# A change to a kernel

A Trainium2 kernel in raw Bass. Each change is traced through the code before it is run; then its result is given, and at the end why.

## The inputs

From the reference program:

~~~python
kernel_name = 'mk_hybrid_d1_jaxref_r8_d2a28d'
~~~

The reference program's inputs, by name, type and shape:

~~~text
L0_attn_a_x: float32 [32, 256, 128]
L0_attn_a_W_qkv: float32 [384, 128]
L0_attn_a_b_qkv: float32 [384]
L0_attn_a_W_out: float32 [128, 128]
L0_attn_a_b_out: float32 [128]
L0_attn_b_Wq: float32 [128, 128]
L0_attn_b_Wk: float32 [128, 128]
L0_attn_b_Wv: float32 [128, 128]
L0_attn_b_Wp: float32 [128, 128]
L0_attn_b_pos_emb_k: float32 [256, 8]
L0_ffn_gate_w: float32 [32, 128]
L0_ffn_gate_bias: float32 [32]
L0_ffn_w_gate: float32 [32, 64, 128]
L0_ffn_w_up: float32 [32, 64, 128]
L0_ffn_w_down: float32 [32, 128, 64]
L0_ffn_sh_gate: float32 [128, 128]
L0_ffn_sh_up: float32 [128, 128]
L0_ffn_sh_down: float32 [128, 128]
~~~

## The kernel

This version passes the check below. Parts that the changes do not touch are left out, as marked.

~~~python
import concourse.bass as bass
from concourse import mybir
from contextlib import ExitStack
BATCH, T, D = 32, 256, 128
P = 128
HALVES = T // P
H = 16
HD = D // H
TOPK = int(T * 0.3)
NE, NI = 32, 64
EB = NE * NI // P
NBLK = EB + 1
NG, GSZ = 8, NE // 8
REL = 128
PAD32 = 32
CH = H // 4
J = 8
A = T // J
HG = 8
VW = HD + 1
EPS = 1e-5
SCALE_A = float(D) ** -0.5
SCALE_B = float(HD) ** -0.5
ROUTED_SCALE = 2.5
GONE = -3.0e38
GONE_BELOW = -2.9e38
class Own:
    def __init__(self, eng, sem):
        self.eng, self.sem, self.n = eng, sem, 0
    def mark(self, ins):
        ins.then_inc(self.sem, 1)
        self.n += 1
        return self.n
    def need(self, n):
        self.eng.wait_ge(self.sem, n)
    def link(self, ins):
        self.need(self.mark(ins))
# ... lines 38 to 43 left out
def build(nc, x, W_qkv, b_qkv, W_out, b_out, Wq, Wk, Wv, Wp, pos, gate_w, gate_bias,
# ... lines 45 to 49 left out
    AX = mybir.AxisListType.X
    ctx = ExitStack()
    with ctx:
        def sb(name, shape, dt=f32):
            return ctx.enter_context(nc.sbuf_tensor(name, shape, dt))
        def sem(name):
            return ctx.enter_context(nc.semaphore(name))
        bank = [ctx.enter_context(nc.psum_tensor(f"bank{i}", [P, 512], f32)) for i in range(8)]
        misc = bank[6:8]
        xres = sb("xres", [P, BATCH * HALVES, D])
        ident = sb("ident", [P, P])
# ... lines 61 to 87 left out
        xn = sb("xn", [P, HALVES, D])
        xT = sb("xT", [P, T])
        mx = sb("mx", [P, HALVES, 8])
# ... lines 91 to 97 stand in the diff
        oT = sb("oT", [P, T])
        sctx = ctx.enter_context(ExitStack())
        def sb_setup(name, shape):
            return sctx.enter_context(nc.sbuf_tensor(name, shape, f32))
        stage = sb_setup("stage", [P, 3, EB, P])
# ... lines 103 to 127 left out
        with nc.Block() as block:
            @block.sync
            def _(sp):
# ... lines 131 to 188 left out
            def _(dve):
# ... lines 190 to 215 left out
                mid = T - J + (J - 1) - REL
# ... lines 217 to 219 left out
                tail = 2 * T + J - mid - 2 * REL
# ... lines 221 to 242 left out
        def sems(tag, names):
            return {n: sem(f"{tag}_{n}") for n in names.split()}
        sctx.close()
        GT = 16
        GROUPS = BATCH * 2
        NB4 = 4
# ... lines 249 to 254 stand in the diff
        q4 = ab("q4", [P, 2, CH, T])
        k4 = ab("k4", [P, 2, CH, T])
        vaug4 = ab("vaug4", [P, 2, HALVES, H, PAD32])
        SS = ab("SS", [P, NB4, GT, T])
        xTc = ab("xTc", [P, T])
        xsum = ab("xsum", [P, 2])
        ktok = ab("ktok", [P, HALVES, D])
        qtok = ab("qtok", [P, HALVES, D])
        qnat = ab("qnat", [P, T])
        gram = ab("gram", [P, D])
        prod = ab("prod", [P, HALVES * H, HD])
        sig = ab("sig", [P, 2, H, HALVES])
        var = ab("var", [P, HALVES * H])
# ... lines 268 to 274 stand in the diff
        shift = ab("shift", [P, GT])
        hi_t = ab("hi_t", [P, 2, GT])
        kk = ab("kk", [P, 2, GT])
# ... lines 278 to 290 stand in the diff
        ring = ab("ring", [P, 4, HALVES, T])
        bnat = ab("bnat", [P, 1])
        bq = ab("bq", [1, D])
        ones128 = ab("ones128", [P, 1])
# ... lines 295 to 301 stand in the diff
        o_all = O[:, 0:HALVES * H * VW].rearrange("p (n w) -> p n w", w=VW)
        def runs(t, lag=0, n=GROUPS):
            return not isinstance(t, int) or 0 <= t - lag < n
        def wait(eng, sm, v):
# ... lines 306 to 313 stand in the diff
            if not isinstance(b, int):
                return b * len(order) + first - sum(max(lag, 0) for lag in order.values()) + list(order).index(what)
            n = first
# ... lines 317 to 322 left out
        def signs(t, what, tiles=GT):
# ... lines 324 to 326 left out
            for c in range(t + 1):
                for o, lag in SIGNS.items():
                    if c == t and o == what:
                        return n + tiles
                    n += GT * (0 <= c - lag < GROUPS)
        def m0_before(b, what):
# ... lines 333 to 338 stand in the diff
            for u in range(4):
                step(u, 0, u)
            with eng.Fori(*BODY) as i:
                for u in range(4):
# ... lines 343 to 349 stand in the diff
            def _(pool):
                own = Own(pool, s["pown"])
                pool.memset(half_p[:, :], 0.5)
                pool.memset(ones128[:, :], 1.0)
                pool.memset(mask_bd[:, :, :], 1.0).then_inc(s["ini"], 1)
                pool.wait_ge(s["ini"], 1)
                pool.affine_select(out=mask_bd[:, :, :], in_=mask_bd[:, :, :], compare_op=ALU.is_ge, fill=0.0, base=0,
                                   pattern=[[-HD, H], [0, HD]], channel_multiplier=1).then_inc(s["ini"], 1)
                pool.iota(iota[:, :, :], [[0, GT], [1, 15]], base=1, channel_multiplier=0,
                          allow_small_or_imprecise_dtypes=True)
                pool.wait_ge(s["ini"], 2)
                pool.affine_select(out=mask_bd[:, :, :], in_=mask_bd[:, :, :], compare_op=ALU.is_ge, fill=0.0, base=HD - 1,
                                   pattern=[[HD, H], [0, HD]], channel_multiplier=-1).then_inc(s["ini"], 1)
                def front(b):
# ... lines 364 to 366 left out
                def guess(b, par):
# ... lines 368 to 372 left out
                    pool.sem_inc(s["u0"], 2)
# ... lines 374 to 376 left out
                def step(t, b, u):
                    par, even = u // 2 % 2, u % 2 == 0
                    bb = t // 2 if isinstance(t, int) else b
                    ahead = not isinstance(bb, int) or 0 <= bb < BATCH - 1
                    def move(k, done, prev, out):
                        wait(pool, s["signs"], signs(t, ("c1", "c2")[k]))
                        kp = kap[:, par, 8 * (u % 2):8 * (u % 2) + 8, :].rearrange("p h i -> p (h i)")
                        pool.sem_inc(s["pgate"], 1)
                        own.link(pool.tensor_scalar(shift[:, :], acc[:, k, u, :], float(T - 2 * TARGET), -0.5 * GAIN[k], ALU.add, ALU.mult))
# ... lines 386 to 404 stand in the diff
            @block.sync
            def _(sp):
                sp.dma_start(bnat[:, :], b_qkv[0:D].rearrange("(n a) -> n a", a=1), allow_slow_non_contiguous=True).then_inc(s["inid"], 16)
                sp.dma_start(bq[:, :], b_qkv[0:D].rearrange("(a n) -> a n", a=1)).then_inc(s["inid"], 16)
                sp.wait_ge(s["inid"], 32)
            @block.tensor
            def _(pe):
                pe.wait_ge(s["ini"], 3)
                pe.wait_ge(s["inid"], 32)
                def use0(n):
                    wait(pe, s["m0c"], n)
                def use1(n):
                    wait(pe, s["m1c"], n)
                def turn_x(b, n):
# ... lines 419 to 422 left out
                    last.then_inc(s["m0"], 1)
# ... lines 424 to 437 left out
                    nc.tensor.matmul(M0[:, 0:T], wqT_a[:, :], xT[:, :], start=True, stop=True).then_inc(s["m0"], 1)
                def k_rows(n):
# ... lines 440 to 443 left out
                def q_rows(n):
# ... lines 445 to 449 left out
                def moments(n):
# ... lines 451 to 454 left out
                def spreads(n):
# ... lines 456 to 463 left out
                wait(pe, s["m0c"], 6)
                for n, f in enumerate((k_rows, q_rows, moments, spreads)):
                    f(n)
                def scores(t, h, u):
                    g = 8 * (u % 2) + h
                    par = u // 2 % 2
                    wait(pe, s["evac"], GT * t + (-2, 0)[h] if h < 2 else GT * t + 2 * h - 4)
# ... lines 471 to 475 left out
                scores(0, 0, 0)
                scores(0, 1, 0)
                def step(t, b, u):
# ... lines 479 to 503 stand in the diff
                        wait(pe, s["oc"], t - 2)
                        use1(m1_before(bb, "n0" if even else "n1"))
                        for i in range(HALVES):
                            for c in range(2):
# ... lines 508 to 514 stand in the diff
                        last.then_inc(s["m0"], 1)
                    def project_o():
                        wait(pe, s["m0c"], m0_before(bb, "oT") + 1)
                        use1(m1_before(bb, "y"))
                        for i in range(HALVES):
                            nc.tensor.matmul(M1[:, i * P:(i + 1) * P], oT[:, i * P:(i + 1) * P], woT[:, :], start=True, stop=False)
                            last = nc.tensor.matmul(M1[:, i * P:(i + 1) * P], ones1[:, :], bo[:, :], start=False, stop=True)
                        last.then_inc(s["m1"], 1)
                    tail = runs(bb, 2, BATCH)
# ... lines 524 to 565 stand in the diff
                own = Own(act, s["aown"])
                act.wait_ge(s["inid"], 32)
                def take_x(n):
                    wait(act, s["m0"], n + 1)
                    own.link(nc.scalar.activation(xT[:, :], M0[:, 0:T], ACT.Copy, accum_out=xsum[:, 0:1]))
                    own.link(nc.scalar.mul(xsum[:, 1:2], xsum[:, 0:1], -1.0 / T))
                    nc.scalar.activation(xTc[:, :], xT[:, :], ACT.Identity, bias=xsum[:, 1:2]).then_inc(s["m0c"], 1)
                def take_q(m, par, n):
                    wait(act, s["m0"], n + 1)
                    for j in range(2):
                        c = 2 * (m % 2) + j
                        if m < 2:
                            last = nc.scalar.activation(q4[:, par, c, :], M0[:, j * T:(j + 1) * T], ACT.Identity, bias=bqk[:, 0, c:c + 1])
# ... lines 579 to 588 stand in the diff
                take_x(0)
                for m in range(4):
# ... lines 591 to 603 stand in the diff
                    front = not isinstance(bb, int) or 0 <= bb < BATCH - 1
                    def count(tt, k, uu, bias, ready, done, part=range(GT)):
                        if part[0] == 0:
                            wait(act, s[ready], tt + 1)
                        for c in part:
# ... lines 609 to 652 stand in the diff
            @block.vector
# ... lines 654 to 659 stand in the diff
                dve.wait_ge(s["ini"], 3)
                def statistics(b):
# ... lines 662 to 671 left out
                def normed(b):
                    dve.wait_ge(s["rstd"], b + 1)
                    for h in range(HALVES):
                        n = V.tensor_scalar(xn[:, h, :], xrow(b, h), mv[:, h, 0:1], rstd[:, h:h + 1], ALU.subtract, ALU.mult)
                    n.then_inc(s["xn"], 1)
                def take_k(n):
                    wait(dve, s["m1"], n + 1)
                    V.tensor_copy(ktok[:, :, :].rearrange("p i d -> p (i d)"), M1[:, 0:T]).then_inc(s["m1c"], 1)
                def take_qr(n):
                    wait(dve, s["m1"], n + 1)
                    V.tensor_copy(qtok[:, :, :].rearrange("p i d -> p (i d)"), M1[:, 0:T]).then_inc(s["m1c"], 1)
                def take_g(n):
                    wait(dve, s["m1"], n + 1)
                    V.tensor_tensor(gram[:, :], M1[:, 0:P], mask_bd[:, :, :].rearrange("p h d -> p (h d)"), ALU.mult).then_inc(s["m1c"], 1)
                def take_mom(b, n):
                    wait(dve, s["m1"], n + 1)
                    wait(dve, s["m1c"], n - 1)
                    V.tensor_tensor(prod[:, :, :].rearrange("p n d -> p (n d)"), M1[:, 0:T], qtok[:, :, :].rearrange("p i d -> p (i d)"),
                                    ALU.mult).then_inc(s["m1c"], 1)
# ... lines 691 to 699 left out
                def step(t, b, u):
                    par, even = u // 2 % 2, u % 2 == 0
                    bb = t // 2 if isinstance(t, int) else b
                    front = not isinstance(bb, int) or 0 <= bb < BATCH - 1
                    tail = runs(bb, 2, BATCH)
                    z1 = (u + 3) % 4
                    z2 = (u + 2) % 4
# ... lines 707 to 712 stand in the diff
                            V.tensor_scalar(SS[:, (u + 1) % 4, c, :], S[h % 3][:, i * T:(i + 1) * T], 1.0, -3.0e38, ALU.mult, ALU.max,
# ... lines 714 to 742 stand in the diff
                        sums = M1[:, :].rearrange("p (i h w) -> p i h w", i=HALVES, h=8)
                        own.link(V.reciprocal(rinv8[:, :, :], sums[:, :, :, HD]))
                        q = 8 * ((u + 1) % 2)
                        V.tensor_tensor(onrm[:, :, :].rearrange("p i (h d) -> p i h d", d=HD)[:, :, q:q + 8, :], sums[:, :, :, 0:HD],
                                        rinv8[:, :, :].unsqueeze(3).to_broadcast([P, HALVES, 8, HD]), ALU.mult).then_inc(s["m1c"], 1)
                        wait(dve, s["m1c"], n1 + 1)
                        dve.sem_inc(s["on"], 1)
                    def check_flags():
                        n1 = m1_before(bb, "f0" if even else "f1")
                        wait(dve, s["m1"], n1 + 1)
                        V.tensor_copy(flags[:, 0:GT], M1[0:1, 0:GT]).then_inc(s["m1c"], 1)
                        wait(dve, s["m1c"], n1 + 1)
# ... lines 755 to 816 stand in the diff
                def redo(dve, V, z):
                    slow = Own(dve, s["slow"])
                    any_failed = dve.value_load(flags[0:1, GT:GT + 1], min_val=0, max_val=P)
                    with dve.If(any_failed > 0):
                        for c in range(GT):
                            failed = dve.value_load(flags[0:1, c:c + 1], min_val=0, max_val=P)
                            with dve.If(failed > 0):
# ... lines 824 to 826 left out
                                for r in range(TOPK // 8 + 1):
                                    slow.link(V.max(mx[:, 0, :], src if r == 0 else w))
# ... lines 829 to 837 stand in the diff
        NBUF = 4
        def xrow(b, h):
# ... lines 840 to 842 left out
        def wait(eng, sm, v):
            if not (isinstance(v, int) and v <= 0):
                eng.wait_ge(sm, v)
        def experts(tag):
# ... lines 847 to 872 left out
            M = bank[3]
# ... lines 874 to 893 left out
            with nc.Block() as block:
                @block.gpsimd
                def _(pool):
# ... lines 897 to 1026 left out
                def _(dve):
# ... lines 1028 to 1031 left out
                        dve.sem_inc(s["gate"], 1)
# ... lines 1033 to 1038 left out
                    def normed(b):
                        dve.wait_ge(s["rstd"], b + 1)
                        for h in range(HALVES):
                            n = V.tensor_scalar(xn[:, h, :], xrow(b, h), mv[:, h, 0:1], rstd[:, h:h + 1], ALU.subtract, ALU.mult)
                        n.then_inc(s["xn"], 1)
# ... lines 1044 to 1131 left out
                    dve.wait_ge(s["yused"], BATCH)
# ... lines 1133 to 1135 left out
        def bb_(name, shape):
            return bctx.enter_context(nc.sbuf_tensor(name, shape, f32))
# ... lines 1138 to 1143 left out
        q1 = bb_("q1", [P, A, HG, J])
# ... lines 1145 to 1147 left out
        qTb = bb_("qTb", [P, 2, J, A])
        kTb = bb_("kTb", [P, 2, T])
        probb = bb_("probb", [P, 4, 2, T])
# ... lines 1151 to 1157 stand in the diff
        PT = bank[4:6]
        O, M = bank[6], bank[7]
        LOADS = 16 * KEYS
# ... lines 1161 to 1164 left out
        WEIGH = {0: (1, 0), 1: (1, 4), 4: (0, 0), 5: (0, 4)}
# ... lines 1166 to 1186 left out
        with nc.Block() as block:
            @block.gpsimd
            def _(pool):
# ... lines 1190 to 1213 left out
            def _(sp):
# ... lines 1215 to 1268 left out
                def weigh(b, par, g, k):
                    if k == 0:
                        pe.wait_ge(s["pt"], UNITS * b + 8 * g + 8)
                        wait(pe, s["oc"], 2 * b + g)
                    hh, t = k // 2, k % 2
                    for c in range(4):
                        h = 4 * hh + c
                        last = nc.tensor.matmul(O[PAD32 * c:PAD32 * (c + 1), hh * P:(hh + 1) * P],
                                                vpad[:, par, t, h, :], pTb[:, g, t, h, :],
                                                start=(t == 0), stop=(t == HALVES - 1), tile_position=(0, PAD32 * c))
                    if k == 2 * HH - 1:
                        last.then_inc(s["pv"], 1)
# ... lines 1281 to 1286 left out
                def turn_o(b, n):
                    pe.wait_ge(s["on"], 2 * b + 2)
                    wait(pe, s["mc"], n)
                    for i in range(HALVES):
                        last = nc.tensor.transpose(M[:, i * P:(i + 1) * P], onrm[:, i, :], ident[:, :])
                    last.then_inc(s["m"], 1)
                def project_o(n):
                    wait(pe, s["mc"], n)
                    for i in range(HALVES):
                        last = nc.tensor.matmul(M[:, i * P:(i + 1) * P], oT[:, i * P:(i + 1) * P], wpT[:, :], start=True, stop=True)
                    last.then_inc(s["m"], 1)
# ... lines 1298 to 1366 left out
                def exponentials(b, u):
                    act.wait_ge(s["nmax"], UNITS * b + u + 1)
                    wait(act, s["pused"], UNITS * b + u - 3)
                    for i in range(2):
                        last = nc.scalar.activation(probb[:, u % 4, i, :], S[u % 4][:, i * T:(i + 1) * T], ACT.Exp,
                                                    bias=nmx[:, u % 4, i:i + 1], scale=1.0)
                    last.then_inc(s["exp"], 1)
                def copy_pt(b, u):
                    p, hg = u // 2, u % 2
                    g, r = p // PER, p % PER
                    act.wait_ge(s["pused"], UNITS * b + u + 1)
                    if r == 0 and hg == 0:
                        wait(act, s["pv"], 2 * b + (g - 1))
                    nc.scalar.copy(pTb[:, g, :, HG * hg:HG * (hg + 1), 4 * J * r:4 * J * (r + 1)],
                                   PT[u % 2][:, :].rearrange("p (t h r) -> p t h r", t=2, h=HG)).then_inc(s["pt"], 1)
# ... lines 1382 to 1422 left out
                    dve.sem_inc(s["gate"], 1)
# ... lines 1424 to 1429 left out
                def normed(b):
                    dve.wait_ge(s["rstd"], b + 1)
                    for h in range(HALVES):
                        n = V.tensor_scalar(xn[:, h, :], xrow(b, h), mv[:, h, 0:1], rstd[:, h:h + 1], ALU.subtract, ALU.mult)
                    n.then_inc(s["xn"], 1)
# ... lines 1435 to 1447 left out
                    dve.sem_inc(s["on"], 1)
# ... lines 1449 to 1518 left out
~~~

## The check

Each version is built for the chip and then run in the instruction-level simulator with its race detector on. The run must end, and the outputs must be finite and agree with the reference within bounds. A version can fail by a data race, a semaphore race, a deadlock, NaN or inf, wrong values, a read of memory that it has not written, or a refusal by the build. The simulator fills memory that was never written with NaN and refuses most reads of bytes that still belong to an earlier tile. The race detector takes semaphore waits and drains, with what follows from them, as order. Queue order serves between TensorE's matmuls and transposes, except in the row-tile case below; on another engine it does not order a compute instruction's write after an earlier compute instruction's read, whatever the distance. It also counts as data races, when nothing orders them, two engines on one PSUM bank and 32-partition quadrant, reads included; two matmuls from different row tiles of one tiling mode into one bank and quadrant; and two Pool instructions in which different Q7 cores both read or both write the same 16 partitions, the cores being counted from each operand's start partition. A wait on an engine's compute instruction covers its earlier compute instructions. Most reads of SBUF or PSUM bytes last written under another tensor's name are refused, padding included.

## Change 1, to the kernel above

~~~diff
--- before.py
+++ after.py
@@ -91,7 +91,8 @@
         mlast = sb("mlast", [P, HALVES, 8])
         nb = sb("nb", [P, 2, HALVES])
         work = sb("work", [P, HALVES, T])
-        prob = sb("prob", [P, 2, HALVES, T])
+        gone = sb("gone", [P, 4, HALVES, T], bf16)
+        minus = sb("minus", [P, P], bf16)
         pT = sb("pT", [P, 2, HALVES, T])
         rinv = sb("rinv", [P, HALVES * H])
         onrm = sb("onrm", [P, HALVES, D])
@@ -249,6 +250,8 @@
         TARGET = TOPK - 8
         Z0, DENS = 0.626, 0.328
         GAIN = (0.7, 0.5)
+        DOWN = 2.0 ** -12
+        STEEP, FAR, APART = 1.0e15, 1.0e20, 1.0 - 2.0 ** -20
         actx = ctx.enter_context(ExitStack())
         def ab(name, shape, dt=f32):
             return actx.enter_context(nc.sbuf_tensor(name, shape, dt))
@@ -268,7 +271,7 @@
         kap = ab("kap", [P, 2, H, HALVES])
         nt0 = ab("nt0", [P, 2, H, HALVES])
         mxs = ab("mxs", [P, NB4, GT])
-        nbs = ab("nbs", [P, NB4, GT])
+        nmx = ab("nmx", [P, NB4, GT])
         acc = ab("acc", [P, 3, NB4, GT])
         nt = ab("nt", [P, 2, GT])
         tmp = ab("tmp", [P, GT])
@@ -278,13 +281,15 @@
         osum = ab("osum", [P, 2, T])
         rinv8 = ab("rinv8", [P, HALVES, 8])
         zt = ab("zt", [P, 2, T])
-        L = ab("L", [P, GT, 16])
+        vraw = ab("vraw", [P, HALVES * H, HD])
+        L = ab("L", [P, 2, GT, 16])
         iota = ab("iota", [P, GT, 15])
         oh = ab("oh", [P, GT, 15])
-        pick = ab("pick", [P, GT, 15])
+        pick = ab("pick", [P, 2, GT, 15])
         nxt = ab("nxt", [P, GT])
         mid = ab("mid", [P, NB4, GT])
         fine = ab("fine", [P, NB4, GT])
+        cut = ab("cut", [P, NB4, GT])
         fail = ab("fail", [P, GT])
         flags = ab("flags", [1, GT + 1], mybir.dt.int32)
         junk = ab("junk", [P, 2, T], mybir.dt.bfloat16)
@@ -295,7 +300,7 @@
         half_p = ab("half_p", [P, HALVES * H])
         mask_bd = ab("mask_bd", [P, H, HD])
         s = sems("a", "mv rstd xn m0 m0c m1 m1c var sig scores evac signs u0 u1 u2 thr failed flag okay "
-                      "exp p pused pt pv on own aown pown slow oc gate pgate upper ini inid")
+                      "diff out pused pt pv on own aown pown slow oc gate pgate upper vput ini inid")
         S = bank[0:3]
         PT = bank[3:5]
         O = bank[5]
@@ -306,8 +311,8 @@
             if not (isinstance(v, int) and v <= 0):
                 eng.wait_ge(sm, v)
         M0, M1 = misc
-        USES = ({"v": 0, "xT": -1, "oT": 2, "q0": -1, "q1": -1, "k0": -1, "k1": -1, "qn": -1},
-                {"f0": 1, "n0": 2, "y": 2, "f1": 1, "n1": 1, "ktok": -1, "qtok": -1, "gram": -1, "mom": -1})
+        USES = ({"v": 0, "xT": -1, "q0": -1, "q1": -1, "k0": -1, "k1": -1, "qn": -1, "oT": 2},
+                {"f0": 1, "n0": 2, "ktok": -1, "qtok": -1, "f1": 1, "gram": -1, "mom": -1, "n1": 1, "y": 2})
         def before(m, b, what):
             order = USES[m]
             first = sum(lag == -1 for lag in order.values())
@@ -333,6 +338,10 @@
             return before(0, b, what)
         def m1_before(b, what):
             return before(1, b, what)
+        HALF = 4
+        def stage(t, u, h):
+            late = 3 if h < HALF else 2
+            return t - late, (u - late) % 4, (h + HALF) % 8
         BODY = (1, BATCH // 2 - 1)
         def schedule(eng, step):
             step(-1, -1, 3)
@@ -343,7 +352,7 @@
                     step(i * 4 + u, i * 2 + u // 2, u)
             for i in (BODY[1], BODY[1] + 1):
                 for u in range(4):
-                    if 4 * i + u <= GROUPS + 2:
+                    if 4 * i + u <= GROUPS + 3:
                         step(4 * i + u, 2 * i + u // 2, u)
         with nc.Block() as block:
             @block.gpsimd
@@ -386,19 +395,42 @@
                         own.link(pool.tensor_tensor(shift[:, :], shift[:, :], kp, ALU.mult))
                         pool.tensor_tensor(out, prev, shift[:, :], ALU.add).then_inc(s[done], 1)
                         pool.wait_ge(s[done], t + 1)
+                    def differences(lag, heads):
+                        if not runs(t, lag):
+                            return
+                        for h in heads:
+                            wait(pool, s["pused"], 8 * (t - lag) + h - 3)
+                            pool.sem_inc(s["pgate"], 1)
+                            for i in range(HALVES):
+                                c = 2 * h + i
+                                last = pool.tensor_scalar(ring[:, h % 4, i, :], SS[:, (u - lag) % 4, c, :], nmx[:, (u - lag) % 4, c:c + 1], DOWN,
+                                                          ALU.add, ALU.mult)
+                            last.then_inc(s["diff"], 1)
                     if runs(t, 1):
                         wait(pool, s["signs"], signs(t - 1, "c3"))
+                        wait(pool, s["failed"], t - 2)
                         pool.sem_inc(s["pgate"], 1)
                         own.mark(pool.tensor_scalar(hi_t[:, u % 2, :], nt[:, 1, :], -1.0, None, ALU.mult))
                         own.link(pool.tensor_scalar(kk[:, u % 2, :], acc[:, 2, (u + 3) % 4, :], -0.5, float(TOPK - T // 2), ALU.mult, ALU.add))
                         pool.sem_inc(s["upper"], 1)
+                    differences(3, (6, 7))
                     if even and ahead:
                         front(bb + 1)
                     if runs(t):
                         move(0, "u1", nt0[:, par, 8 * (u % 2):8 * (u % 2) + 8, :].rearrange("p h i -> p (h i)"), nt[:, 0, :])
+                    if runs(t, 2):
+                        wait(pool, s["okay"], t - 1)
+                    differences(2, (0, 1, 2))
+                    if runs(t):
                         move(1, "u2", nt[:, 0, :], nt[:, 1, :])
                     if not even and ahead:
                         guess(bb + 1, (par + 1) % 2)
+                    differences(2, (3, 4, 5))
+                    if even and runs(bb, 0, BATCH):
+                        wait(pool, s["m0c"], m0_before(bb, "v") + 1)
+                        wait(pool, s["pv"], 8 * (t - 2))
+                        pool.sem_inc(s["pgate"], 1)
+                        pool.tensor_copy(vaug4[:, par, :, :, 0:HD].rearrange("p t h d -> p (t h) d"), vraw[:, :, :]).then_inc(s["vput"], 1)
                     if u == 3:
                         own.end()
                 schedule(pool, step)
@@ -479,25 +511,32 @@
                     even = u % 2 == 0
                     bb = t // 2 if isinstance(t, int) else b
                     front = not isinstance(bb, int) or 0 <= bb < BATCH - 1
-                    if runs(t, 2):
+                    def judged():
                         wait(pe, s["failed"], t - 1)
                         use1(m1_before(bb, "f0" if even else "f1"))
                         nc.tensor.matmul(M1[0:1, 0:GT], ones128[:, :], fail[:, :], start=True, stop=True).then_inc(s["m1"], 1)
-                    def turn(h):
-                        wait(pe, s["p"], 8 * (t - 2) + h + 1)
+                    def turn(g, h):
+                        if not runs(g):
+                            return
+                        wait(pe, s["diff"], 8 * g + h + 1)
+                        wait(pe, s["out"], 8 * g + h + 1)
+                        wait(pe, s["pt"], 8 * g + h - 1)
                         for i in range(HALVES):
                             for k in range(HALVES):
-                                last = nc.tensor.transpose(PT[h % 2][:, k * T + i * P:k * T + (i + 1) * P],
-                                                           prob[:, h % 2, i, k * P:(k + 1) * P], ident[:, :])
+                                o = PT[h % 2][:, k * T + i * P:k * T + (i + 1) * P]
+                                nc.tensor.matmul(o, ring[:, h % 4, i, k * P:(k + 1) * P], ident[:, :], start=True, stop=False)
+                                last = nc.tensor.matmul(o, gone[:, h % 4, i, k * P:(k + 1) * P], minus[:, :], start=False, stop=True)
                         last.then_inc(s["pused"], 1)
-                    def weigh(h):
-                        g = 8 * (u % 2) + h
-                        wait(pe, s["pt"], 8 * (t - 2) + h + 1)
+                    def weigh(g, v, h):
+                        if not runs(g):
+                            return
+                        wait(pe, s["pt"], 8 * g + h + 1)
                         if h == 0:
-                            wait(pe, s["oc"], t - 2)
+                            wait(pe, s["oc"], g)
+                            pe.wait_ge(s["vput"], bb)
                         for k in range(HALVES):
                             last = nc.tensor.matmul(O[PAD32 * (h % 4):PAD32 * (h % 4 + 1), (h // 4) * T:(h // 4 + 1) * T],
-                                                    vaug4[:, (u // 2 + 1) % 2, k, g, :], pT[:, h % 2, k, :],
+                                                    vaug4[:, v // 2, k, 8 * (v % 2) + h, :], pT[:, h % 2, k, :],
                                                     start=(k == 0), stop=(k == HALVES - 1), tile_position=(0, PAD32 * (h % 4)))
                         last.then_inc(s["pv"], 1)
                     def turn_sums():
@@ -508,7 +547,7 @@
                                 last = nc.tensor.transpose(M1[:, (i * 2 + c) * P:(i * 2 + c + 1) * P], osum[:, c, i * P:(i + 1) * P], ident[:, :])
                         last.then_inc(s["m1"], 1)
                     def turn_o():
-                        pe.wait_ge(s["on"], t - 2)
+                        pe.wait_ge(s["on"], 2 * (bb - 1))
                         use0(m0_before(bb, "oT"))
                         for i in range(HALVES):
                             last = nc.tensor.transpose(M0[:, i * P:(i + 1) * P], onrm[:, i, :], ident[:, :])
@@ -524,42 +563,45 @@
                     for h in range(8):
                         if h + 2 < 8 and runs(t, -1):
                             scores(t + 1, h + 2, u + 1)
-                        if runs(t, 2) and h >= 1:
-                            turn(h - 1)
+                        g, v, hh = stage(t, u, h)
+                        if hh >= 1:
+                            turn(g, hh - 1)
+                        else:
+                            turn(t - 3, 7)
+                            weigh(t - 3, (u + 1) % 4, 6)
                         if even:
                             if h == 0 and runs(bb, 0, BATCH):
                                 values(m0_before(bb, "v"))
                             if h == 2 and front:
                                 turn_x(bb + 1, m0_before(bb, "xT"))
-                            if h == 3 and tail:
-                                turn_o()
-                            if h == 5 and tail:
-                                project_o()
                             if front:
                                 for m in ({4: (0, 1), 5: (2,), 6: (3,)}.get(h, ())):
                                     project(m, m0_before(bb, ("q0", "q1", "k0", "k1")[m]))
                                 if h == 7:
                                     queries(m0_before(bb, "qn"))
-                        elif front and 2 <= h <= 5:
-                            if h == 2:
+                        else:
+                            if h == 0 and tail:
+                                turn_o()
+                            if h == 0 and front:
                                 wait(pe, s["m0c"], m0_before(bb, "qn") + 1)
-                            (k_rows, q_rows, moments, spreads)[h - 2](m1_before(bb, ("ktok", "qtok", "gram", "mom")[h - 2]))
-                        if h == 1 and runs(t, 3):
+                            if h in (0, 1, 3, 4) and front:
+                                m = (0, 1, 3, 4).index(h)
+                                (k_rows, q_rows, moments, spreads)[m](m1_before(bb, ("ktok", "qtok", "gram", "mom")[m]))
+                            if h == 6 and tail:
+                                project_o()
+                        if h == 2 and runs(t, 2):
+                            judged()
+                        if h == 5 and runs(t, 3):
                             turn_sums()
-                        if runs(t, 2) and h >= 2:
-                            weigh(h - 2)
+                        if hh >= 2:
+                            weigh(g, v, hh - 2)
+                        elif hh == 0:
+                            weigh(t - 3, (u + 1) % 4, 7)
                     if even and front:
                         wait(pe, s["m0c"], m0_before(bb, "k1") + 1)
-                    if runs(t, 2):
-                        turn(7)
                     if runs(t, -2):
                         scores(t + 2, 0, u + 2)
-                    if runs(t, 2):
-                        weigh(6)
-                    if runs(t, -2):
                         scores(t + 2, 1, u + 2)
-                    if runs(t, 2):
-                        weigh(7)
                 schedule(pe, step)
             @block.scalar
             def _(act):
@@ -579,10 +621,10 @@
                     if m >= 2:
                         last = nc.scalar.copy(k4[:, par, 2 * (m % 2):2 * (m % 2) + 2, :].rearrange("p c t -> p (c t)"), M0[:, :])
                     last.then_inc(s["m0c"], 1)
-                def take_v(slot, n):
+                def take_v(b, n):
                     wait(act, s["m0"], n + 1)
-                    nc.scalar.copy(vaug4[:, slot, :, :, 0:HD].rearrange("p t h d -> p (t h) d"),
-                                   M0[:, 0:T].rearrange("p (n d) -> p n d", d=HD)).then_inc(s["m0c"], 1)
+                    wait(act, s["vput"], b)
+                    nc.scalar.copy(vraw[:, :, :].rearrange("p n d -> p (n d)"), M0[:, 0:T]).then_inc(s["m0c"], 1)
                 def take_qn(n):
                     wait(act, s["m0"], n + 1)
                     nc.scalar.activation(qnat[:, :], M0[:, 0:T], ACT.Identity, bias=bnat[:, 0:1]).then_inc(s["m0c"], 1)
@@ -591,13 +633,22 @@
                     take_q(m, 0, m + 1)
                 take_qn(5)
                 own.end()
-                def exponentials(t, h, u):
-                    wait(act, s["p"], 8 * (t - 2) + h - 3)
+                def outsiders(g, v, h):
+                    if not runs(g):
+                        return
+                    wait(act, s["pused"], 8 * g + h - 3)
                     for i in range(HALVES):
                         c = 2 * h + i
-                        last = nc.scalar.activation(ring[:, h % 4, i, :], SS[:, (u + 2) % 4, c, :], ACT.Exp,
-                                                    bias=nbs[:, (u + 2) % 4, c:c + 1], scale=SCALE_A)
-                    last.then_inc(s["exp"], 1)
+                        last = nc.scalar.activation(gone[:, h % 4, i, :], SS[:, v, c, :], ACT.Relu,
+                                                    bias=cut[:, v, c:c + 1], scale=-STEEP)
+                    last.then_inc(s["out"], 1)
+                def exponentials(g, h):
+                    if not runs(g):
+                        return
+                    wait(act, s["pused"], 8 * g + h + 1)
+                    wait(act, s["pv"], 8 * g + h - 1)
+                    nc.scalar.activation(pT[:, h % 2, :, :].rearrange("p t i -> p (t i)"), PT[h % 2][:, :], ACT.Exp,
+                                         scale=SCALE_A / DOWN).then_inc(s["pt"], 1)
                 def step(t, b, u):
                     par, even = u // 2 % 2, u % 2 == 0
                     bb = t // 2 if isinstance(t, int) else b
@@ -609,44 +660,42 @@
                             wait(act, s["signs"], signs(t, done, c) - 1)
                             nc.scalar.activation(junk[:, c % 2, :], SS[:, uu % 4, c, :], ACT.Sign, bias=bias(c),
                                                  accum_out=acc[:, k, uu % 4, c:c + 1]).then_inc(s["signs"], 1)
-                    if runs(t, 3):
-                        wait(act, s["pv"], 8 * (t - 2))
-                        nc.scalar.copy(osum[:, :, :].rearrange("p c i -> p (c i)"), O[:, :]).then_inc(s["oc"], 1)
-                    def copy_pt(h):
-                        wait(act, s["pused"], 8 * (t - 2) + h + 1)
-                        wait(act, s["pv"], 8 * (t - 2) + h - 1)
-                        nc.scalar.copy(pT[:, h % 2, :, :].rearrange("p t i -> p (t i)"), PT[h % 2][:, :]).then_inc(s["pt"], 1)
                     PASS = (("u0", "c1", lambda c: nt0[:, par, 8 * (u % 2) + c // 2, c % 2:c % 2 + 1]),
                             ("u1", "c2", lambda c: nt[:, 0, c:c + 1]),
                             ("u2", "c3", lambda c: nt[:, 1, c:c + 1]))
                     CUTS = ((0, 6, 11, 16), (0, 5, 11, 16), (0, 5, 10, 16))
                     for h in range(9):
-                        if h < 8 and h > 0 and runs(t, 2):
-                            exponentials(t, h, u)
+                        g, v, hh = stage(t, u, h)
+                        if h < 8 and h != HALF:
+                            outsiders(g, v, hh)
+                        if h == HALF:
+                            exponentials(t - 3, 7)
+                            if runs(t, 2):
+                                wait(act, s["okay"], t - 1)
+                            outsiders(g, v, 0)
                         if runs(t):
                             k, j = h // 3, h % 3
                             ready, done, bias = PASS[k]
                             if h == 0:
                                 wait(act, s["evac"], GT * t + GT)
                             count(t, k, u, bias, ready, done, range(CUTS[k][j], CUTS[k][j + 1]))
-                        if h == 0 and runs(t, 2):
-                            wait(act, s["okay"], t - 1)
-                            exponentials(t, 0, u)
+                        if h == HALF and runs(t, 3):
+                            wait(act, s["pv"], 8 * (t - 2))
+                            nc.scalar.copy(osum[:, :, :].rearrange("p c i -> p (c i)"), O[:, :]).then_inc(s["oc"], 1)
+                        if h < 8 and h != HALF:
+                            exponentials(g, hh - 1)
                         if h == 0 and even and runs(bb, 0, BATCH):
-                            take_v(par, m0_before(bb, "v"))
-                        if h >= 1 and runs(t, 2):
-                            copy_pt(h - 1)
+                            take_v(bb, m0_before(bb, "v"))
                         if even and front:
                             if h == 2:
                                 take_x(m0_before(bb, "xT"))
-                        if even and h == 3 and runs(bb, 2, BATCH):
-                            wait(act, s["m0"], m0_before(bb, "oT") + 1)
-                            nc.scalar.copy(oT[:, :], M0[:, 0:T]).then_inc(s["m0c"], 1)
-                        if even and front:
                             for m in ({4: (0, 1), 5: (2,), 6: (3,)}.get(h, ())):
                                 take_q(m, (par + 1) % 2, m0_before(bb, ("q0", "q1", "k0", "k1")[m]))
                             if h == 7:
                                 take_qn(m0_before(bb, "qn"))
+                        if not even and h == 1 and runs(bb, 2, BATCH):
+                            wait(act, s["m0"], m0_before(bb, "oT") + 1)
+                            nc.scalar.copy(oT[:, :], M0[:, 0:T]).then_inc(s["m0c"], 1)
                     if u == 3:
                         own.end()
                 schedule(act, step)
@@ -654,6 +703,7 @@
             def _(dve):
                 own = Own(dve, s["own"])
                 V = nc.vector
+                own.link(V.tensor_scalar(minus[:, :], ident[:, :], -1.0, None, ALU.mult))
                 va = vaug4[:, :, :, :, :].rearrange("p a t h w -> p (a t h) w")
                 own.link(V.memset(va, 0.0))
                 own.link(V.memset(va[:, :, HD:VW], 1.0))
@@ -707,6 +757,10 @@
                     def evac(h):
                         if not runs(t, -1):
                             return
+                        if h % HALF == 0 and runs(t, 3):
+                            wait(dve, s["diff"], 8 * (t - 3) + h + HALF)
+                            wait(dve, s["out"], 8 * (t - 3) + h + HALF)
+                            dve.sem_inc(s["gate"], 1)
                         wait(dve, s["scores"], 8 * (t + 1) + h + 1)
                         for i in range(HALVES):
                             c = 2 * h + i
@@ -714,29 +768,59 @@
                                             accum_out=mxs[:, (u + 1) % 4, c:c + 1]).then_inc(s["evac"], 1)
                         if h == 7:
                             wait(dve, s["evac"], GT * (t + 1) + GT)
-                            own.mark(V.tensor_scalar(nbs[:, (u + 1) % 4, :], mxs[:, (u + 1) % 4, :], -SCALE_A, None, ALU.mult))
-                    def judge():
-                        V.tensor_scalar(fail[:, :], fine[:, z2, :], -1.0, 1.0, ALU.mult, ALU.add).then_inc(s["failed"], 1)
-                    taken = [0]
-                    def largest(p):
-                        if not runs(t, 1):
+                            own.mark(V.tensor_scalar(nmx[:, (u + 1) % 4, :], mxs[:, (u + 1) % 4, :], -1.0, None, ALU.mult))
+                    def largest(lag, p, between):
+                        if not runs(t, lag):
                             return
-                        if p > 0:
-                            own.need(taken[0])
+                        z, y = (u - lag) % 4, (u - lag + 1) % 2
+                        if own.n:
+                            own.need(own.n)
                         for i in range(2):
                             c = 2 * p + i
-                            n = own.mark(V.scalar_tensor_tensor(zt[:, i, :], SS[:, z1, c, :], hi_t[:, u % 2, c:c + 1], SS[:, z1, c, :],
+                            n = own.mark(V.scalar_tensor_tensor(zt[:, i, :], SS[:, z, c, :], hi_t[:, y, c:c + 1], SS[:, z, c, :],
                                                                 ALU.is_le, ALU.mult))
+                        next(between, None)
                         for i in range(2):
                             own.need(n - 1 + i)
-                            m = own.mark(V.max(L[:, 2 * p + i, 0:8], zt[:, i, :]))
+                            m = own.mark(V.max(L[:, y, 2 * p + i, 0:8], zt[:, i, :]))
+                        next(between, None)
                         for i in range(2):
                             own.need(m - 1 + i)
-                            n = own.mark(V.match_replace(zt[:, i, :], L[:, 2 * p + i, 0:8], zt[:, i, :], GONE))
+                            n = own.mark(V.match_replace(zt[:, i, :], L[:, y, 2 * p + i, 0:8], zt[:, i, :], GONE))
+                        next(between, None)
                         for i in range(2):
                             own.need(n - 1 + i)
-                            m = own.mark(V.max(L[:, 2 * p + i, 8:16], zt[:, i, :]))
-                        taken[0] = m
+                            m = own.mark(V.max(L[:, y, 2 * p + i, 8:16], zt[:, i, :]))
+                        next(between, None)
+                    def picks():
+                        if not runs(t, 2):
+                            return
+                        y = (u + 1) % 2
+                        hot = own.mark(V.tensor_tensor(oh[:, :, :], iota[:, :, :], kk[:, y, :].unsqueeze(2).to_broadcast([P, GT, 15]), ALU.is_equal))
+                        yield
+                        own.need(own.n)
+                        first = own.mark(V.tensor_tensor(pick[:, 0, :, :], oh[:, :, :], L[:, y, :, 0:15], ALU.mult))
+                        second = own.mark(V.tensor_tensor(pick[:, 1, :, :], oh[:, :, :], L[:, y, :, 1:16], ALU.mult))
+                        above = own.mark(V.tensor_tensor(fine[:, z2, :], L[:, y, :, 0], hi_t[:, y, :], ALU.is_lt))
+                        yield
+                        own.need(second)
+                        mids = own.mark(V.tensor_reduce(mid[:, z2, :], pick[:, 0, :, :], AX, ALU.add))
+                        nexts = own.mark(V.tensor_reduce(nxt[:, :], pick[:, 1, :, :], AX, ALU.add))
+                        yield
+                        own.need(nexts)
+                        between = own.mark(V.tensor_tensor(cut[:, z2, :], nxt[:, :], mid[:, z2, :], ALU.add))
+                        own.need(between)
+                        apart = own.mark(V.scalar_tensor_tensor(nxt[:, :], mid[:, z2, :], APART, nxt[:, :], ALU.mult, ALU.is_gt))
+                        yield
+                        own.need(apart)
+                        own.mark(V.tensor_scalar(cut[:, z2, :], cut[:, z2, :], 0.5 * STEEP, None, ALU.mult))
+                        positive = own.mark(V.scalar_tensor_tensor(tmp[:, :], mid[:, z2, :], 1.0e-6, nxt[:, :], ALU.is_gt, ALU.mult))
+                        yield
+                        own.need(positive)
+                        both = own.mark(V.tensor_tensor(fine[:, z2, :], fine[:, z2, :], tmp[:, :], ALU.mult))
+                        yield
+                        own.need(both)
+                        V.tensor_scalar(fail[:, :], fine[:, z2, :], -1.0, 1.0, ALU.mult, ALU.add).then_inc(s["failed"], 1)
                     def normalise():
                         n1 = m1_before(bb, "n0" if even else "n1")
                         wait(dve, s["m1"], n1 + 1)
@@ -755,62 +839,42 @@
                         own.link(V.tensor_reduce(flags[:, GT:GT + 1], flags[:, 0:GT], AX, ALU.max))
                         redo(dve, V, z2)
                         dve.sem_inc(s["okay"], 1)
-                    def probabilities(h):
-                        if not runs(t, 2):
-                            return
-                        wait(dve, s["exp"], 8 * (t - 2) + h + 1)
-                        wait(dve, s["pused"], 8 * (t - 2) + h - 1)
-                        for i in range(HALVES):
-                            c = 2 * h + i
-                            n = V.scalar_tensor_tensor(prob[:, h % 2, i, :], SS[:, z2, c, :], mid[:, z2, c:c + 1], ring[:, h % 4, i, :],
-                                                       ALU.is_ge, ALU.mult)
-                        n.then_inc(s["p"], 1)
                     if even and front:
                         statistics(bb + 1)
-                    if runs(t, 2):
-                        judge()
+                    chosen = picks()
                     for h in range(8):
                         evac(h)
-                        if h == 0 and runs(t, 1):
+                        if h == 0:
+                            next(chosen, None)
+                            largest(2, 7, iter(()))
+                            next(chosen, None)
+                        if h == 1:
+                            next(chosen, None)
+                        if h == 1 and runs(t, 1):
                             wait(dve, s["upper"], t)
-                        if h == 0 and runs(t, 1):
                             dve.sem_inc(s["gate"], 1)
-                            largest(0)
-                        if h == 0 and runs(t, 2):
+                        if h == 3 and runs(t, 2):
                             check_flags()
-                        if h == 1 and even and front:
-                            normed(bb + 1)
-                        if h >= 1:
-                            probabilities(h - 1)
-                            largest(h)
-                        if h == 1 and runs(t, 3):
+                        if h == 6 and runs(t, 3):
                             normalise()
                         if front and not even:
-                            if h in (2, 3, 4):
-                                (take_k, take_qr, take_g)[h - 2](m1_before(bb, ("ktok", "qtok", "gram")[h - 2]))
+                            if h in (1, 2, 4):
+                                m = (1, 2, 4).index(h)
+                                (take_k, take_qr, take_g)[m](m1_before(bb, ("ktok", "qtok", "gram")[m]))
                             elif h == 5:
                                 take_mom(bb + 1, m1_before(bb, "mom"))
-                        if h == 6 and even and tail:
+                        if h == 7 and not even and tail:
                             wait(dve, s["m1"], m1_before(bb, "y") + 1)
                             for i in range(HALVES):
                                 n = V.tensor_tensor(xrow(bb - 2, i), xrow(bb - 2, i), M1[:, i * P:(i + 1) * P], ALU.add)
                             n.then_inc(s["m1c"], 1)
-                    if runs(t, 1):
-                        own.need(own.n)
-                        n = own.mark(V.tensor_tensor(oh[:, :, :], iota[:, :, :], kk[:, u % 2, :].unsqueeze(2).to_broadcast([P, GT, 15]), ALU.is_equal))
-                        probabilities(7)
-                        own.need(n)
-                        own.link(V.tensor_tensor(pick[:, :, :], oh[:, :, :], L[:, :, 0:15], ALU.mult))
-                        n = own.mark(V.tensor_reduce(mid[:, z1, :], pick[:, :, :], AX, ALU.add))
-                        own.mark(V.tensor_tensor(fine[:, z1, :], L[:, :, 0], hi_t[:, u % 2, :], ALU.is_lt))
-                        own.need(n)
-                        own.link(V.tensor_tensor(pick[:, :, :], oh[:, :, :], L[:, :, 1:16], ALU.mult))
-                        own.link(V.tensor_reduce(nxt[:, :], pick[:, :, :], AX, ALU.add))
-                        own.link(V.tensor_tensor(nxt[:, :], nxt[:, :], mid[:, z1, :], ALU.is_lt))
-                        own.link(V.scalar_tensor_tensor(tmp[:, :], mid[:, z1, :], 0.0, nxt[:, :], ALU.is_gt, ALU.mult))
-                        own.link(V.tensor_tensor(fine[:, z1, :], fine[:, z1, :], tmp[:, :], ALU.mult))
-                    else:
-                        probabilities(7)
+                        if h >= 1:
+                            largest(1, h - 1, chosen if h <= 2 else iter(()))
+                        if h == 2:
+                            for _ in chosen:
+                                pass
+                        if h == 1 and even and front:
+                            normed(bb + 1)
                     if u == 3:
                         dve.sem_inc(s["gate"], 1)
                         own.end()
@@ -829,9 +893,9 @@
                                     if r == TOPK // 8:
                                         slow.link(V.memset(mx[:, 0, TOPK % 8:8], GONE))
                                     slow.link(V.match_replace(w, mx[:, 0, :], src if r == 0 else w, GONE))
-                                slow.link(V.tensor_scalar(w, w, GONE_BELOW, -1.0e30, ALU.is_gt, ALU.mult))
+                                slow.link(V.tensor_scalar(w, w, GONE_BELOW, -FAR, ALU.is_gt, ALU.mult))
                                 slow.link(V.tensor_tensor(src, src, w, ALU.add))
-                                slow.link(V.memset(mid[:, z, c:c + 1], -1.0e29))
+                                slow.link(V.memset(cut[:, z, c:c + 1], -0.5 * FAR * STEEP))
                                 dve.sem_clear(s["slow"])
                 schedule(dve, step)
         actx.close()
@@ -1151,7 +1215,7 @@
         pTb = bb_("pTb", [P, HALVES, HALVES, H, P])
         osumb = bb_("osumb", [P, HALVES, HH, P])
         rinvb = bb_("rinvb", [P, H])
-        nmx = bb_("nmx", [P, 4, 2])
+        nmx = bb_("nmxb", [P, 4, 2])
         scr = nc.dram_tensor("q_rows", (2, H, HD, J, A), f32, kind="Internal").ap()
         s = sems("b", "mv rstd xn m mc q1 scw qd qz scores nmax exp pused pt pv oc on ini own pown gate turned")
         S = bank[0:4]
~~~

### Trace

1. Hunks in diff order.
 - Buffers: `prob` goes; `gone` (bf16, 4 slots), `minus` (bf16), `vraw` and `cut` come; `L` and `pick` double; `nbs` becomes `nmx`.
 - Semaphores: `exp`/`p` become `diff`/`out`; `vput` is new.
 - `USES` is reordered, `stage()` is added, and the last step becomes 67.
 - Pool: `differences` into `ring`; copy of `vraw` into `vaug4`.
 - PE: `turn` becomes a matmul pair; `weigh`, `turn_o`, `project_o`, `judged` and the k/q rows move.
 - ACT: `outsiders`; `exponentials` from PT into `pT`; `take_v` into `vraw`; the `osum` copy moves from the step's start to `h == HALF`; the `oT` copy moves to odd steps.
 - DVE: `picks` generator, `largest` spread over two steps, `cut`; the redo writes `cut`.
 - Part b: only the tensor name `nmxb`.

2. Operands. `turn` computes `ring.T @ ident` (fp32), then adds `gone.T @ minus` (bf16) with `start=False`. The PSUM page of the Trainium skill says a first matmul clears the whole bank's bits over its quadrants. Each block's pair is finished before the next block's `start=True`, so each addition finds its bits set. Pool touches only SBUF here. The definition of `bf16` is in left-out lines. `minus` is written and linked at DVE's start. PE reads it after `out`, which follows `okay` from DVE, so that read is ordered.

3. Values. `gone = Relu(-1e15*S + cut)` with `cut = 0.5e15*(mid+nxt)`. Kept scores give 0. With `mid > 1e-6` and a gap above 2^-20 relative, a dropped score gives at least about 500, times 362 in the Exp scale, hence 0. In the redo, 1e35 - 5e34 = 5e34, and times 362 it is about 1.8e37, finite in fp32. No inf arises.

4. Ring slots. `differences` waits `pused >= 8g+h-3`, which covers index 8g+h-4, the slot's previous user. `outsiders` has the same wait. `turn` waits `pt >= 8g+h-1`, which covers the Exp read of that PT bank two heads back. `exponentials` waits `pv >= 8g+h-1` for `pT`. These pair up.

5. SS reuse. Can `evac` of group t+1 overwrite slot t-3 too early? At h=0 it waits `diff` and `out` for 8(t-3)+4, at h=4 for 8(t-3)+8. Heads 0..3 and 4..7 respectively are thus read. `nmx` is rewritten at h=7, after both waits.

6. M1 order. PE issues: even f0 (h2), n0 (h5); odd ktok (h0), qtok (h1), f1 (h2), gram (h3), mom (h4), n1 (h5), y (h6). `USES[1]` lists exactly that. DVE empties f0 h3, n0 h6; ktok h1, qtok h2, f1 h3, gram h4, mom h5, n1 h6, y h7. The orders agree. M0: v, xT, q0, q1, k0, k1, qn, then oT in the odd step; this agrees too.

7. DVE `picks`. At h0 `oh`, then after `largest(2,7)` the products, which need `own.n` and so both L halves. At h1 come the reductions, then four resumptions inside `largest(1,0)` end with `failed`. At t=65 `largest(1,...)` returns at once, and `for _ in chosen` at h=2 finishes the generator. `hi_t` and `kk` are overwritten only after `failed >= t-2`. This holds.

8. `vaug4`. Pool's copy for batch bb waits `pv >= 8(t-2)`, so groups t-4 and t-3, the slot's former owners, are weighed. `weigh(...,0)` waits `vput >= bb`, and group t-2 belongs to batch bb-1. Fine.

9. The moved `osum` copy against PE's order, at an even step with `front`. ACT, iteration h=4, in program order: `exponentials(t - 3, 7)`, the `okay` wait, `outsiders(g, v, 0)`, `count(...)`, then `wait(act, s["pv"], 8 * (t - 2))` and the copy from `O`. Only after these comes `for m in ({4: (0, 1), ...` with `take_q`. What supplies the last `pv`?

10. PE, iteration h=4: `stage` gives hh = (4+4)%8 = 0, so `turn(t - 3, 7)` and `weigh(t - 3, ..., 6)` are issued. Then, as t is even, `project(0)` and `project(1)`. At the very end comes `elif hh == 0: weigh(t - 3, (u + 1) % 4, 7)`. That last weigh is the 8(t-2)-th `pv`.

11. Numbers at t=4, bb=2 (first trip of the Fori, u=0; `front` holds, and `runs(t, 3)` holds with group 1). ACT waits `pv >= 16`. After `weigh(1, .., 6)` `pv` is 15. The M0 count is `2*8 + 6 - 2 + index`: v 20, xT 21, q0 22, q1 23. `project(1, 23)` needs M0 empty of q0, i.e. `m0c >= 23`, and that increment is `take_q(0)`'s `.then_inc(s["m0c"], 1)`. ACT reaches it only after the `osum` copy. So PE stands at `project(1)` before `weigh(1, .., 7)`, and ACT stands at `pv >= 16` before `take_q(0)`.

12. Could the cycle be open? The body of `project` is partly left out, but it is handed `m0_before(bb, "q1")` = 23, and `use0(n)` is the wait for it. Each q use fills both halves of M0 (`M0[:, j * T:(j + 1) * T]`, j = 0, 1), one bank, so without a wait project(1) would collide with ACT's read. No other engine increments `pv` or empties q0. In the version before, the `osum` copy stood at the step's start and so did not sit between PE's project(1) and its `take_q(0)`.

13. Earlier steps. At t=3 (odd) no project stands between, so weigh(0,7) is issued and ACT passes. At t=0 and t=2 `runs(t, 3)` is false. The first meeting is t=4, and it depends on no timing, because both engines' queues are in program order.

14. Weighing. The slots, use orders, values and new operands trace cleanly. The one fault is a certain cycle between PE and ACT at step 4: `project(1)` waits for `take_q(0)`, behind a `pv` wait that only the later `weigh(..., 7)` can meet. The forecast is that the kernel hangs before any output of the first layer is complete.

Verdict before the run: it deadlocks (chance of passing: 6 in 100).

### Result

The version deadlocked.

~~~text
DeadlockException: Deadlock detected!
simulate(): machine quiescent with 24 timeline(s) still parked — deadlock:
  Core 0: ACT waits for PE, PE waits for ACT.
  The program has branches, so an instruction said to be still to come may never run.
  Core 0: ACT is stuck at I-4307 (TensorCopy, kernel.py:684): a_pv (Sem134) is 15 and must be >= 16. PE I-1707 (Matmult, kernel.py:538) adds 1 on each pass of its loop, and PE is stuck in that loop at I-1817; 85 more instructions would add to it.
  Core 0: PE is stuck at I-1817 (Matmult, kernel.py:459): a_m0c (Sem115) is 22 and must be >= 23. ACT I-4167 (TensorCopy, kernel.py:627) adds 1 on each pass of its loop, a
~~~

## Trying a fix

Steps 9 to 11 found this: ACT stands at a_pv 15 of 16, PE in its loop at a_m0c 22 of 23; the printed message is cut after that. The repair must issue `weigh(t - 3, (u + 1) % 4, 7)` before `project(1)`; the moved `osum` copy stays.

~~~diff
--- before.py
+++ after.py
@@ -570,4 +570,5 @@
                             turn(t - 3, 7)
                             weigh(t - 3, (u + 1) % 4, 6)
+                            weigh(t - 3, (u + 1) % 4, 7)
                         if even:
                             if h == 0 and runs(bb, 0, BATCH):
@@ -596,6 +597,4 @@
                         if hh >= 2:
                             weigh(g, v, hh - 2)
-                        elif hh == 0:
-                            weigh(t - 3, (u + 1) % 4, 7)
                     if even and front:
                         wait(pe, s["m0c"], m0_before(bb, "k1") + 1)
~~~

The early weigh needs `pt` from `exponentials(t - 3, 7)`, the first act of ACT's h=4 iteration, which needs only `turn(t - 3, 7)` and the weigh of head 5, both issued already. Then `pv` reaches 16 before `project(1)`. Counts and bank uses are unchanged. Steps after t=4 have never run, so a hidden race or value fault is the main risk; the later waits trace cleanly. Chance of passing: 75 in 100.

The patched version passed the check.

The patched version passes, so the cycle is gone; it was not run on a chip. It cures the fault and keeps the change whole. PE no longer issues `project(0)`, or in odd steps `spreads`, between the weighs of heads 6 and 7; `project(1)` could not stand there while the `osum` copy stands ahead of `take_q(0)`, since it needs `take_q(0)`. The text above the patch says that the repair "must issue" the last weigh before `project(1)`; by the code, placing the `osum` copy after the `take_q` loop at `h == HALF` would break the cycle too.

## Why change 1 failed

The deciding rule comes from the code: each engine meets its own waits in program order, so an increment that stands behind a wait cannot help to meet it.

Before the change the `osum` copy and its `pv` wait stood at the start of ACT's step, and the last weighs that it waited for stood at the end of PE's previous step, ahead of the projections.

A chip would hang too (not run): the Trainium skill's overview has each engine run its own stream, synchronised only by semaphores, and its hang guide names unsatisfiable waits as a cause.

The trace in hindsight. The forecast was right. Steps 9, 10 and 11 decided it, with the ACT order, the PE order and the two counts. Step 12 rested on the left-out body of `project`; the message settles that doubt, since PE is stuck at a Matmult that waits on `m0c`. The failing run stopped at t=4, so it did not test the claims of steps 2 to 8 beyond there; the patched version keeps the slots, values and use orders that they describe, and passes the check.

To carry over. When a change moves a wait into the middle of a software-pipelined step, list what the other engine issues before the increment that meets it, and check that none of it waits on work standing behind the moved wait.
